# A change to a kernel

A Trainium2 kernel in raw Bass. Each change is traced through the code before it is run; then its result is given, and at the end why.

## The inputs

From the reference program:

~~~python
kernel_name = 'mk_flamingo_gated_d2_seqx_r8_3b70f5'
~~~

The reference program's inputs, by name, type and shape:

~~~text
x: float32 [32, 128, 128]
ctx_1024: float32 [32, 128, 128]
g_xattn: float32 [2]
g_ffn: float32 [2]
L0_xattn_ifgate_w: float32 [16, 384]
L0_xattn_ifgate_b: float32 [16]
L0_xattn_outnorm_w: float32 [128]
L0_ffn_W1: float32 [512, 128]
L0_ffn_b1: float32 [512]
L0_ffn_W2: float32 [128, 512]
L0_ffn_b2: float32 [128]
L1_ffn_gate_weight: float32 [8, 128]
L1_ffn_w1: float32 [8, 512, 128]
L1_ffn_b1: float32 [8, 512]
L1_ffn_w2: float32 [8, 128, 512]
L1_ffn_b2: float32 [8, 128]
~~~

## The kernel

This version passes the check below. Parts that the changes do not touch are left out, as marked.

~~~python
from contextlib import ExitStack
import concourse.bass as bass
import concourse.mybir as mybir
F32 = mybir.dt.float32
BF16 = mybir.dt.bfloat16
I32 = mybir.dt.int32
U32 = mybir.dt.uint32
ALU = mybir.AluOpType
ACT = mybir.ActivationFunctionType
AX = mybir.AxisListType.X
P = 128
B = 32
D = 128
NH, DH = 8, 16
HID = 512
NC = HID // P
E = 8
G4 = B // 4
TOK = B * P
KTH = 4 * 128 * 6
MAGIC = 12582912.0
BIG = 1e30
LN_EPS, NORM_EPS, BACKEND_EPS = 1e-5, 1e-6, 5e-5
GATE_CAP = 15.0
VW = DH + 1
RC = 32
CHUNKS = [(0, 32), (32, 32), (64, 32), (96, 16), (112, 16)]
NRC = len(CHUNKS)
R9 = 5 * 16
SHIFT = [31] + [29 - 2 * n for n in range(15)] + [0]
ROUNDS = len(SHIFT)
NS = 2
RW = P + 1
def program(nc, x, ctx_, g_x, g_f, if_w, if_b, on_w, a_w1, a_b1, a_w2, a_b2, gate_w, m_w1, m_b1, m_w2, m_b2, out):
    with ExitStack() as stack:
        def sb(name, shape, dt=F32):
            return stack.enter_context(nc.sbuf_tensor(name, shape, dt))
        def sem(name):
            return stack.enter_context(nc.semaphore(name))
        def dram(name, shape, dt):
            return nc.dram_tensor(name, shape, dt)
        xs = sb("xs", [P, B, D])
# ... lines 43 to 45 left out
        A = sb("A", [P, 16384])
        Bm = sb("Bm", [P, 14848])
        slab = sb("slab", [P, 2048])
        slab2 = sb("slab2", [P, 512])
        PS = stack.enter_context(nc.psum_tensor("PS", [P, 8, 512], F32))
# ... lines 51 to 69 left out
        xTsq = Bm[:, 1024:2048].rearrange("p (s t) -> p s t", s=2)
        dsq = Bm[:, 2048:6144].rearrange("p (b j) -> p b j", b=B)
        dist = Bm[:, 6144:10240].rearrange("p (b j) -> p b j", b=B)
        dring = A[:, 0:8192].rearrange("p (s r j) -> p s r j", s=2, r=RC)
        kb = A[:, 8192:16384].bitcast(BF16).rearrange("p (i j) -> p i j", i=P)
        rring = Bm[:, 0:2 * (RC + 1) * RW].rearrange("p (s r j) -> p s r j", s=2, r=RC + 1)
        o0 = 2 * (RC + 1) * RW
        r9 = Bm[:, o0:o0 + 9 * RW].rearrange("p (r j) -> p r j", r=9)
        o0 += 9 * RW
        ch_m = Bm[:, o0:o0 + 1024].rearrange("p (r j) -> p r j", r=8)
        ch_g = Bm[:, o0 + 1024:o0 + 2048].rearrange("p (r j) -> p r j", r=8)
        ch_k = Bm[:, o0 + 2048:o0 + 3072].rearrange("p (r j) -> p r j", r=8)
        ch_s = Bm[:, o0 + 3072:o0 + 4096].rearrange("p (r j) -> p r j", r=8)
        o0 += 4096
        ch_d = Bm[:, o0:o0 + 512].bitcast(BF16).rearrange("p (r j) -> p r j", r=8)
        scanmask = Bm[:, o0 + 512:o0 + 1024].bitcast(BF16).rearrange("p (r j) -> p r j", r=8)
        path = Bm[:, 0:4096].rearrange("p (b j) -> p b j", b=B)
        x4 = A[:, 0:4096].rearrange("p (b d) -> p b d", b=B)
        x4h = A[:, 4096:6144].bitcast(BF16)
        x4l = A[:, 6144:8192].bitcast(BF16)
        x4f = A[:, 8192:9216].rearrange("p (s t) -> p s t", s=2)
        hf = A[:, 9216:11264].rearrange("p (s t) -> p s t", s=4)
        hh = A[:, 11264:13312].bitcast(BF16).rearrange("p (s c t) -> p s c t", s=2, c=NC)
        hl = A[:, 13312:15360].bitcast(BF16).rearrange("p (s c t) -> p s c t", s=2, c=NC)
        w1h = xn_w1[:, 0:2048].bitcast(BF16).rearrange("p (e c t) -> p e c t", e=E, c=NC)
        w1l = xn_w1[:, 2048:4096].bitcast(BF16).rearrange("p (e c t) -> p e c t", e=E, c=NC)
        w2h = kT_w2[:, 0:2048].bitcast(BF16).rearrange("p (e c t) -> p e c t", e=E, c=NC)
        w2l = kT_w2[:, 2048:4096].bitcast(BF16).rearrange("p (e c t) -> p e c t", e=E, c=NC)
# ... lines 98 to 100 left out
        neg = sb("neg", [P, P], BF16)
        iota2 = sb("iota2", [P, P])
        ones = sb("ones", [P, P])
        selb = slab2[:, 0:256].bitcast(BF16).rearrange("p (k t) -> p k t", k=4)
# ... lines 105 to 144 left out
        ee = sb("ee", [B, P + 4])
        rowm = sb("rowm", [B, P])
        pathm = Bm[:, 4096:8192].rearrange("p (b j) -> p b j", b=B)
        hmm = sb("hmm", [P, 2, B])
# ... lines 149 to 162 left out
        d_dram = dram("d_scratch", (B, P, P), F32).ap()
        S = {n: sem(n) for n in (
            "pool_step", "dve_step", "act_step",
            "consts_made", "small_in", "b2_in", "small_turned", "small_kept", "tg_in_ready", "tg_ready",
            "csq_done", "bn_done", "ln_sqrt", "ln_done", "q_turned", "c_turned", "q_kept", "k_kept",
            "gates_summed", "gates_biased", "gates_capped", "nlf_ready", "cumsum_done", "a_ready", "a_turned",
            "m_ready", "m_turned", "m_tok_ready", "expnm_ready", "parts_ready", "mblk_ready", "vaug_ready",
            "kslot_ready", "qslot_ready", "ld_ready", "sc_ready", "exp_done", "prod_done", "av_done", "o_kept",
            "gain_ready", "norm_step", "onto_step", "osq_done", "osum_done", "osqrt_done", "x2_ready",
            "mm_ready", "mm_turned", "mm_global", "mm_spread", "scale_ready", "x_scaled", "xq_ready",
            "xq_turned", "xqT_kept", "aw_in", "w_scaled", "wq_ready", "wq_turned", "wq_kept",
            "ffn1_done", "gelu_done", "h_scaled", "hq_ready", "b2_added", "ffn2_done", "ffn2_added",
            "x3T_turned", "x3T_kept", "dsum_done", "dsq_ready", "dist_ready", "d_out", "row_done",
            "r9_in", "left_ready", "k_made", "k_cut", "k_in",
            "track_done", "e_turned", "e_kept", "path_ready", "expanded", "expanded_added",
            "raw_turned", "raw_kept", "w_split",
            "x4_turned", "x4_kept", "x4_split", "logits_done", "count_ready", "count_all", "gates_ready", "late_added", "bias_added", "gb_kept",
            "gt_turned", "gt_kept", "gb_done", "gb_added", "h_ready", "h_gelu", "h_high", "h_low_even", "h_low_odd", "y_ready",
            "y_added", "stored")}
        x_in = [sem(f"x_in{c}") for c in range(4)]
        ctx_in = [sem(f"ctx_in{c}") for c in range(4)]
        d_in = [sem(f"d_in{c}") for c in range(2)]
        raw_in = [sem(f"raw_in{c}") for c in range(2)]
        def bank(n, a=0, b=512):
            return PS[:, n, a:b]
        def bankb(n):
            return PS[:, n, 0:256].bitcast(BF16)
        def g4(ap, g):
            return ap[:, 4 * g:4 * g + 4]
        def four(ap):
            return ap.rearrange("p (k t) -> p k t", k=4)
        def rep(ap, n):
            return ap.unsqueeze(1).to_broadcast([ap.shape[0], n, ap.shape[1]])
        def heads(m):
            return oall[:, bass.ds(m * 4, 4), :].rearrange("p b (h w) -> p (b h) w", h=NH)
        def last(ap, n):
            return ap.unsqueeze(2).to_broadcast([ap.shape[0], ap.shape[1], n])
        def raw_load(pool, n):
            if n < E:
                dst, src = four(wraw[:, n % 2, :]), m_w1[n].rearrange("(c p) d -> p c d", c=NC)
            else:
                dst, src = wraw[:, n % 2, :], m_w2[n - E]
            pool.dma_start(dst, src).then_inc(raw_in[n % 2], 16)
        def steps_out(sp, c):
            first, rows = CHUNKS[c]
            h = rows // 4
            sp.wait_ge(S["k_cut"], c + 1)
            for q in range(4):
                sp.dma_start(kb[0:B, first + h * q:first + h * q + h], ch_d[32 * q:32 * q + 32, 0:h]).then_inc(S["k_in"], 16)
        def back_steps(dve, link, c):
            h = CHUNKS[c][1] // 4
            cm, cg, ck, cs_, cd = (v[:, 0:h] for v in (ch_m, ch_g, ch_k, ch_s, ch_d))
            dve.wait_ge(S["r9_in"], R9 * (c + 1))
            if c >= 1:
                dve.wait_ge(S["k_made"], c)
            link(dve.tensor_tensor(cm, r9[:, 0:h, 0:P], r9[:, 0:h, 1:RW], ALU.min))
            dve.tensor_tensor(cg, r9[:, 0:h, 0:P], r9[:, 0:h, 1:RW], ALU.is_le)
            dve.tensor_tensor(cm, r9[:, 1:h + 1, 0:P], cm, ALU.is_ge).then_inc(S["left_ready"], 1)
            if c == NRC - 1:
                dve.wait_ge(S["left_ready"], NRC)
                link(dve.tensor_tensor(ck, rep(iota2[:], h), cg, ALU.subtract))
                link(dve.tensor_tensor(ck, ck, cm, ALU.mult))
            else:
                dve.wait_ge(S["k_made"], c + 1)
            fl = lambda v: v.rearrange("p r j -> p (r j)")
            link(dve.tensor_tensor_scan(fl(cs_), fl(scanmask[:, 0:h]), fl(ck), 0.0, ALU.mult, ALU.max))
            if c >= 1:
                dve.wait_ge(S["k_in"], 64 * c)
            dve.tensor_copy(cd[:, :, 0:1], cs_[:, :, 0:1])
            dve.tensor_tensor(cd[:, :, 1:P], cs_[:, :, 1:P], cs_[:, :, 0:P - 1], ALU.subtract).then_inc(S["k_cut"], 1)
        block = stack.enter_context(nc.Block())
        @block.sync
        def _(sp):
            small = [(ifw_n, if_w), (ifb_b[:], if_b.partition_broadcast(P)),
                     (onw_b[:], on_w.partition_broadcast(P)),
                     (tgr[:, 0:2], g_x.partition_broadcast(P)), (tgr[:, 2:4], g_f.partition_broadcast(P)),
                     (ab1_n, a_b1.rearrange("(c p) -> c p", c=NC)), (ab2_b[:], a_b2.partition_broadcast(P)),
                     (gw_n, gate_w), (mb1_n, m_b1.rearrange("e (c p) -> (e c) p", c=NC))]
            for c in range(4):
                sp.dma_start(xs[:, 8 * c:8 * c + 8], x[8 * c:8 * c + 8].rearrange("b t d -> t b d")).then_inc(x_in[c], 16)
                sp.dma_start(cs[:, 8 * c:8 * c + 8], ctx_[8 * c:8 * c + 8].rearrange("b t d -> t b d")).then_inc(ctx_in[c], 16)
                if c == 0:
                    for dst, src in small:
                        sp.dma_start(dst, src).then_inc(S["small_in"], 16)
            sp.wait_ge(S["consts_made"], 1)
            for k in range(4):
                sp.dma_start(b2blk[8 * k:8 * k + 8, k, :], m_b2).then_inc(S["b2_in"], 16)
            sp.wait_ge(S["q_turned"], G4)
            sp.dma_start(w1n.rearrange("p (c d) -> p c d", c=NC), a_w1.rearrange("(c p) d -> p c d", c=NC)).then_inc(S["aw_in"], 16)
            sp.dma_start(w2n, a_w2).then_inc(S["aw_in"], 16)
            for g in range(G4):
                sp.wait_ge(S["dist_ready"], g + 1)
                sp.dma_start(d_dram[4 * g:4 * g + 4].rearrange("b i j -> i b j"), g4(dist, g)).then_inc(S["d_out"], 16)
            sp.wait_ge(S["d_out"], 16 * G4)
            for c in range(2):
                sp.dma_start(dring[0:B, c], d_dram[:, RC * c:RC * c + RC]).then_inc(d_in[c], 16)
            for c, (first, rows) in enumerate(CHUNKS):
                if c >= 1:
                    steps_out(sp, c - 1)
                    sp.wait_ge(S["left_ready"], c)
                sp.wait_ge(S["row_done"], first + rows)
                h = rows // 4
                above = rring[0:B, (c - 1) % 2, CHUNKS[c - 1][1]] if c else rring[0:B, 0, 0]
                sp.dma_start(r9[0:B, 0], above).then_inc(S["r9_in"], 16)
                for q in range(4):
                    lo = 0 if q else 1
                    sp.dma_start(r9[32 * q:32 * q + 32, lo:h + 1], rring[0:B, c % 2, h * q + lo:h * q + h + 1]).then_inc(S["r9_in"], 16)
                if c < 2:
                    sp.dma_start(dring[0:B, c], d_dram[:, RC * (c + 2):RC * (c + 3)]).then_inc(d_in[c], 16)
            steps_out(sp, NRC - 1)
            for blk in range(2 * NS):
                sp.wait_ge(S["bias_added"], blk + 1)
                sp.dma_start(out[4 * blk:4 * blk + 4].rearrange("b t d -> t b d"), g4(xs, blk)).then_inc(S["stored"], 16)
            with sp.Fori(2 * NS, G4) as blk:
                sp.wait_ge(S["y_added"], blk * E + (E + 2))
                sp.dma_start(out[bass.ds(blk * 4, 4)].rearrange("b t d -> t b d"),
                             xs[:, bass.ds(blk * 4, 4)]).then_inc(S["stored"], 16)
            sp.wait_ge(S["stored"], 16 * G4)
        @block.gpsimd
        def _(pool):
            steps = [0]
            def link(ins):
                steps[0] += 1
                ins.then_inc(S["pool_step"], 1)
                pool.wait_ge(S["pool_step"], steps[0])
# ... lines 288 to 294 left out
            pool.iota(hidx[:], [[1, 8]], base=0, channel_multiplier=0)
            pool.iota(iota2[:], [[2, P]], base=0, channel_multiplier=0, allow_small_or_imprecise_dtypes=True)
            pool.memset(mhalf[:], -0.5)
            link(pool.memset(b2blk[:], 0.0))
            line = [[1, P]]
            pool.affine_select(out=identf[:], in_=identf[:], compare_op=ALU.not_equal, fill=1.0, base=0, pattern=line, channel_multiplier=-1)
            pool.affine_select(out=identb[:], in_=identb[:], compare_op=ALU.not_equal, fill=1.0, base=0, pattern=line, channel_multiplier=-1)
            pool.affine_select(out=tri[:], in_=tri[:], compare_op=ALU.is_ge, fill=0.0, base=0, pattern=line, channel_multiplier=-1)
            pool.affine_select(out=neg[:], in_=neg[:], compare_op=ALU.is_ge, fill=-BIG, base=0, pattern=line, channel_multiplier=-1).then_inc(S["consts_made"], 1)
            for c in range(4):
                pool.wait_ge(ctx_in[c], 16)
# ... lines 306 to 310 left out
            def slot_keys(g, k):
                pool.wait_ge(S["sc_ready"], g * 8 + (2 * k + 2))
                pool.tensor_copy(kslot[:, k % 2, :], kT[:, bass.ds(g * 512 + k * P, P)]).then_inc(S["kslot_ready"], 1)
            def squares(m):
                pool.wait_ge(S["o_kept"], m * 8 + 10)
                o3 = heads(m)[:, :, 0:DH]
                pool.tensor_tensor(osq[:, bass.ds(m * 512, 512)].rearrange("p (m w) -> p m w", w=DH), o3, o3, ALU.mult).then_inc(S["osq_done"], 1)
            def chain(ins, m, i):
                ins.then_inc(S["onto_step"], 1)
                pool.wait_ge(S["onto_step"], m * 3 + i)
            def normed(m):
                pool.wait_ge(S["osum_done"], m + 1)
                t = osq[:, bass.ds(m * 512, 512)]
                f = fin[:, 1, bass.ds(m * 32, 32)]
                chain(pool.tensor_tensor(f, f, mhalf[:], ALU.pow), m, 1)
                chain(pool.tensor_tensor(t.rearrange("p (m w) -> p m w", w=DH), heads(m)[:, :, 0:DH], last(f, DH), ALU.mult), m, 2)
            def onto(m):
                t4 = four(osq[:, bass.ds(m * 512, 512)])
                chain(pool.tensor_tensor(t4, t4, rep(onw_b[:], 4), ALU.mult), m, 3)
                row = xs[:, bass.ds(m * 4, 4), :]
                pool.tensor_tensor(row, row, t4, ALU.add).then_inc(S["x2_ready"], 1)
# ... lines 332 to 343 left out
            pool.wait_ge(S["ln_done"], 2 * G4)
            pool.tensor_tensor(xs[:], xs[:], rep(ab2_b[:], B), ALU.add).then_inc(S["b2_added"], 1)
            raw_load(pool, 0)
            raw_load(pool, 1)
            pool.wait_ge(S["dsum_done"], G4)
            for n in range(2 * E):
                wh, wl = (w1h, w1l) if n < E else (w2h, w2l)
                pool.wait_ge(S["raw_kept"], n + 1)
                if n + 2 < 2 * E:
                    raw_load(pool, n + 2)
                src = four(wcp[:, n % 2, :])
                link(pool.tensor_scalar(wh[:, n % E], src, 1.0, 0.0, ALU.mult, ALU.add))
                pool.tensor_tensor(wl[:, n % E], src, wh[:, n % E], ALU.subtract).then_inc(S["w_split"], 1)
            link(pool.memset(scanmask, 1.0))
            link(pool.memset(scanmask[:, :, 0:1], 0.0))
            for c in range(NRC - 1):
                h = CHUNKS[c][1] // 4
                pool.wait_ge(S["left_ready"], c + 1)
                link(pool.tensor_tensor(ch_k[:, 0:h], rep(iota2[:], h), ch_g[:, 0:h], ALU.subtract))
                pool.tensor_tensor(ch_k[:, 0:h], ch_k[:, 0:h], ch_m[:, 0:h], ALU.mult).then_inc(S["k_made"], 1)
            for g in range(G4):
                pool.wait_ge(S["x4_kept"], g + 1)
                w = slice(512 * g, 512 * g + 512)
                pool.tensor_tensor(x4l[:, w], x4f[:, g % 2, :], x4h[:, w], ALU.subtract).then_inc(S["x4_split"], 1)
            def low(blk, e, c):
                pool.wait_ge(S["h_high"], blk * (E * NC) + (e * NC + c + 1))
                pool.tensor_tensor(hl[:, e % 2, c, :], hf[:, c, :], hh[:, e % 2, c, :], ALU.subtract)\
                    .then_inc(S["h_low_even" if c % 2 == 0 else "h_low_odd"], 1)
            with pool.Fori(0, NS) as blk:
                for e in range(E):
# ... lines 374 to 380 left out
        def _(act):
            steps = [0]
            def link(ins):
                steps[0] += 1
                ins.then_inc(S["act_step"], 1)
                act.wait_ge(S["act_step"], steps[0])
            def ln(n):
                for h in range(2):
                    act.wait_ge(S["bn_done"], 2 * n + h + 1)
                    act.activation(lnt[:, 5, 16 * h:16 * h + 16], lnt[:, 4, 16 * h:16 * h + 16], ACT.Sqrt, bias=cst[:, 0:1]).then_inc(S["ln_sqrt"], 1)
# ... lines 391 to 413 left out
                def keep(m):
                    act.wait_ge(S["av_done"], g * 8 + (m + 3))
                    o = 2 * VW * (m % 2)
                    own = PS[:, 6 + m % 2, o:o + 4 * 7 * VW].rearrange("p (j w) -> p j w", j=4)[:, :, 0:VW]
                    act.activation(oall[:, bass.ds(g * 4 + m // 2, 1), 4 * VW * (m % 2):4 * VW * (m % 2) + 4 * VW]
                                   .rearrange("p b (j w) -> p (b j) w", j=4), own, ACT.Copy).then_inc(S["o_kept"], 1)
# ... lines 420 to 453 left out
            for g in range(G4 + 1):
                if g < G4:
                    act.wait_ge(S["x3T_turned"], g + 1)
                    if g >= 2:
                        act.wait_ge(S["dsum_done"], g - 1)
                    act.activation(xT2[:, g % 2, :], bank(g % 2), ACT.Copy, scale=-2.0)
                    act.activation(xTsq[:, g % 2, :], bank(g % 2), ACT.Square).then_inc(S["x3T_kept"], 1)
                if g >= 1:
                    act.wait_ge(S["dsq_ready"], g)
                    act.activation(g4(dist, g - 1), g4(dsq, g - 1), ACT.Sqrt).then_inc(S["dist_ready"], 1)
            for n in range(2 * E):
                if n >= 2:
# ... lines 466 to 476 left out
            def gelu(blk, e):
                for c in range(NC):
                    act.wait_ge(S["h_ready"], blk * (E * NC) + (e * NC + c + 1))
                    act.wait_ge(S["h_low_even" if c % 2 == 0 else "h_low_odd"], blk * (2 * E) + (2 * e + c // 2 + 1))
                    b1 = small_t[:, 48 + e * NC + c:49 + e * NC + c]
                    act.activation(hf[:, c, :], bank(c), ACT.Gelu_apprx_tanh, bias=b1).then_inc(S["h_gelu"], 1)
            def keep_y(blk, e):
                act.wait_ge(S["y_ready"], blk * E + (e + 3))
                act.activation(ykept[:, bass.ds(blk * (512 * E) + e * 512, 512)], bank(4 + e % 2), ACT.Copy).then_inc(S["y_added"], 1)
# ... lines 486 to 505 left out
        def _(dve):
            steps = [0]
            def link(ins):
                steps[0] += 1
                ins.then_inc(S["dve_step"], 1)
                dve.wait_ge(S["dve_step"], steps[0])
            def ts(out, a, s1, s2, op0, op1=ALU.bypass):
                return dve.tensor_scalar(out, a, s1, s2, op0, op1)
            def ln_stats(n, h):
                w = slice(16 * h, 16 * h + 16)
                t = lambda k: lnt[:, k, w]
                dve.tensor_tensor(t(0), bns[:, w, 1], bns[:, w, 4], ALU.add)
                dve.tensor_tensor(t(1), bns[:, w, 1], bns[:, w, 4], ALU.subtract)
                link(dve.tensor_tensor(t(2), bns[:, w, 2], bns[:, w, 5], ALU.add))
                ts(t(3), t(0), 0.5, None, ALU.mult)
                link(dve.tensor_tensor(t(6), t(1), t(1), ALU.mult))
                link(ts(t(6), t(6), 0.25, None, ALU.mult))
                dve.scalar_tensor_tensor(out=t(4), in0=t(2), scalar=1.0 / D, in1=t(6), op0=ALU.mult, op1=ALU.add).then_inc(S["bn_done"], 1)
            def ln_scales(n, h):
                w = slice(16 * h, 16 * h + 16)
                dve.wait_ge(S["ln_sqrt"], 2 * n + h + 1)
                link(dve.reciprocal(lnt[:, 7, w], lnt[:, 5, w]))
            def ln_apply(h, src, dst):
                for b in range(16 * h, 16 * h + 16):
                    ins = ts(dst[:, b, :], src[:, b, :], lnt[:, 3, b:b + 1], lnt[:, 7, b:b + 1], ALU.subtract, ALU.mult)
                    if b % 4 == 3:
                        ins.then_inc(S["ln_done"], 1)
            def ln(n, src, dst, src_ready=None):
                for h in range(2):
                    for b in range(16 * h, 16 * h + 16):
                        if src_ready is not None:
                            src_ready(b)
                        ins = dve.bn_stats(bns[:, b, :], src[:, b, :])
                    link(ins)
                    ln_stats(n, h)
                for h in range(2):
                    ln_scales(n, h)
                    ln_apply(h, src, dst)
            def spread(n):
                dve.wait_ge(S["mm_turned"], n + 1)
                link(dve.tensor_reduce(gq[0:2, 0:1], PS[0:2, 7, 0:P], AX, ALU.max))
                ts(gq[0:2, 2:4], identf[0:2, 0:2], gq[0:2, 0:1], None, ALU.mult).then_inc(S["mm_global"], 1)
                dve.wait_ge(S["mm_spread"], n + 1)
                link(dve.tensor_copy(mm[:, 2:4], bank(7, P, P + 2)))
            def affine(o):
                q = lambda k: qs[:, o + k:o + k + 1]
                link(dve.tensor_tensor(q(0), mm[:, 2:3], mm[:, 3:4], ALU.add))
                link(ts(q(1), q(0), 1.0 / 255.0, 1e-8, ALU.mult, ALU.max))
                link(dve.reciprocal(q(0), q(1)))
                link(ts(q(2), q(0), mm[:, 3:4], MAGIC, ALU.mult, ALU.add))
                link(ts(q(2), q(2), MAGIC, -128.0, ALU.subtract, ALU.add))
                link(ts(q(2), q(2), -128.0, 127.0, ALU.max, ALU.min))
                ts(q(3), q(2), -1.0, MAGIC + 127.0, ALU.mult, ALU.add)
                link(ts(q(2), q(2), -1.0, MAGIC - 128.0, ALU.mult, ALU.add))
# ... lines 560 to 587 left out
            def x_here(b):
                if b % 8 == 0:
                    dve.wait_ge(x_in[b // 8], 16)
# ... lines 591 to 601 left out
            link(dve.scalar_tensor_tensor(out=wtmp[:, HID:2 * HID], in0=w2n, scalar=-1.0, in1=w2n, op0=ALU.mult, op1=ALU.max))
            dve.tensor_reduce(mm[:, 0:2], wtmp.rearrange("p (w c) -> p w c", w=2), AX, ALU.max).then_inc(S["mm_ready"], 1)
            dve.wait_ge(S["gates_summed"], 1)
            dve.tensor_tensor(pre, bank(4).rearrange("p (b w) -> p b w", b=B), rep(ifb_b[:], B), ALU.add).then_inc(S["gates_biased"], 1)
            spread(0)
            link(ts(qs[:, 0:2], mm[:, 2:4], 1.0 / 127.0, 1e-8, ALU.mult, ALU.max))
# ... lines 608 to 619 left out
            for g in range(G4):
                dve.tensor_tensor_scan(av[:, 1, g, :], av[:, 0, g, :], av[:, 0, g, :], -3e38, ALU.max, ALU.max).then_inc(S["m_ready"], 1)
            for j in range(2):
                dve.wait_ge(S["m_turned"], j + 1)
# ... lines 624 to 637 left out
            def weights_of(g, k, half):
                u = g * 8 + (2 * k + half)
                dve.wait_ge(S["exp_done"], u + 3)
                dve.wait_ge(S["sc_ready"], u + 5)
                dve.wait_ge(S["av_done"], u + 1)
                dve.tensor_tensor(smat[:, half, :].rearrange("p (j c) -> p j c", j=2),
                                  decay[:, half, :].rearrange("p (j c) -> p j c", j=2),
                                  PS[:, 2 + 2 * half:4 + 2 * half, 0:256], ALU.mult).then_inc(S["prod_done"], 1)
            def slot_queries(g, k):
                dve.wait_ge(S["sc_ready"], g * 8 + (2 * k + 2))
                for r in range(2):
                    ins = ts(qslot[:, k % 2, r], qT[:, bass.ds(g * 512 + k * P, P)], pm[:, r:r + 1], None, ALU.mult)
                ins.then_inc(S["qslot_ready"], 1)
            def divisors(m):
                f = lambda k: fin[:, k, bass.ds(m * 32, 32)]
                dve.wait_ge(S["o_kept"], m * 8 + 10)
                s3 = heads(m)[:, :, DH:VW]
                chain(dve.scalar_tensor_tensor(out=f(0).unsqueeze(2), in0=s3, scalar=-1.0, in1=s3, op0=ALU.mult, op1=ALU.max), m, 1)
                chain(dve.scalar_tensor_tensor(out=f(0), in0=f(0), scalar=4 * BACKEND_EPS,
                                              in1=expnm[:].rearrange("p b h -> p (b h)")[:, bass.ds(m * 32, 32)],
                                              op0=ALU.add, op1=ALU.max), m, 2)
                dve.scalar_tensor_tensor(out=f(2), in0=f(0), scalar=NORM_EPS, in1=f(0), op0=ALU.mult, op1=ALU.mult)
            def mean_squares(m):
                f = lambda k: fin[:, k, bass.ds(m * 32, 32)]
                dve.wait_ge(S["osq_done"], m + 1)
                chain(dve.tensor_reduce(f(1), osq[:, bass.ds(m * 512, 512)].rearrange("p (m w) -> p m w", w=DH), AX, ALU.add), m, 3)
                dve.scalar_tensor_tensor(out=f(1), in0=f(1), scalar=1.0 / DH, in1=f(2), op0=ALU.mult, op1=ALU.add).then_inc(S["osum_done"], 1)
            def x_stats(m):
                dve.wait_ge(S["x2_ready"], m + 1)
                for k in range(4):
                    dve.bn_stats(bns[:].rearrange("p b s -> p (b s)")[:, bass.ds(m * 24 + 6 * k, 6)],
                                 xs[:].rearrange("p b d -> p (b d)")[:, bass.ds(m * 512 + P * k, P)])
            def x_range(m, w):
                op = ALU.max if w == 0 else ALU.min
                return dve.tensor_reduce(hmm[:, w, bass.ds(m * 4, 4)], xs[:, bass.ds(m * 4, 4), :], AX, op)
            def chain(ins, m, i):
                ins.then_inc(S["norm_step"], 1)
                dve.wait_ge(S["norm_step"], m * 3 + i)
# ... lines 676 to 680 left out
            def group(g, norm=True, stats=True, more=True):
# ... lines 682 to 693 left out
                if not norm:
                    dve.wait_ge(S["w_scaled"], 1)
                    link(ts(wtmp, wtmp, MAGIC - 127.0, MAGIC + 127.0, ALU.max, ALU.min))
                    ts(wqb, wtmp, MAGIC, None, ALU.subtract).then_inc(S["wq_ready"], 1)
                weights_of(g, 2, 0)
                slot_queries(g, 3)
# ... lines 700 to 739 left out
            link(ts(hmm[:, 1, :], hmm[:, 1, :], -1.0, None, ALU.mult))
            dve.tensor_reduce(mm[:, 0:2], hmm[:], AX, ALU.max).then_inc(S["mm_ready"], 1)
            ln_apply(0, xs, xn)
            spread(1)
# ... lines 744 to 750 left out
            for c in range(4):
                v = xn_w1[:, 1024 * c:1024 * c + 1024]
                dve.wait_ge(S["x_scaled"], c + 1)
                link(ts(v, v, qs[:, affine_x + 2:affine_x + 3], qs[:, affine_x + 3:affine_x + 4], ALU.max, ALU.min))
                ts(xq[:, 1024 * c:1024 * c + 1024], v, MAGIC, None, ALU.subtract).then_inc(S["xq_ready"], 1)
            for nb in range(G4):
                dve.wait_ge(S["gelu_done"], NC * (nb + 1))
# ... lines 758 to 770 left out
            def add2(nb):
                dve.wait_ge(S["ffn2_done"], nb + 1)
                dve.scalar_tensor_tensor(out=g4(xs, nb), in0=four(bank(nb % 2)), scalar=qs[:, 13:14], in1=g4(xs, nb),
                                         op0=ALU.mult, op1=ALU.add).then_inc(S["ffn2_added"], 1)
            dve.wait_ge(S["b2_added"], 1)
            for nb in range(G4):
                v = hid[:, :, 512 * nb:512 * nb + 512]
                dve.wait_ge(S["h_scaled"], nb + 1)
                link(ts(v, v, qs[:, affine_h + 2:affine_h + 3], qs[:, affine_h + 3:affine_h + 4], ALU.max, ALU.min))
                ts(hq[:, :, 512 * nb:512 * nb + 512], v, MAGIC, None, ALU.subtract).then_inc(S["hq_ready"], 1)
                if nb >= 1:
                    add2(nb - 1)
# ... lines 783 to 785 left out
            for g in range(G4):
                dve.wait_ge(S["dsum_done"], g + 1)
                for k in range(4):
                    ins = ts(dsq[:, 4 * g + k, :], bank(2 + g % 2, P * k, P * k + P), aa[:, 4 * g + k:4 * g + k + 1], 0.0, ALU.add, ALU.max)
                ins.then_inc(S["dsq_ready"], 1)
            dve.wait_ge(S["d_out"], 16 * G4)
            rr = Bm[0:B, 0:2 * (RC + 1) * RW]
            link(dve.memset(rr, BIG))
            link(dve.memset(rring[0:B, 0, 0, 0:1], 0.0))
            dve.memset(ee[:], 2.0 * (P - 1))
            for c, (first, rows) in enumerate(CHUNKS):
                if c >= 2:
                    dve.wait_ge(S["r9_in"], R9 * (c - 1))
                for r in range(rows):
                    i = first + r
                    if i % RC == 0:
                        dve.wait_ge(d_in[i // RC % 2], 16 * (i // (2 * RC) + 1))
                    if c >= 1 and r == rows // 2:
                        back_steps(dve, link, c - 1)
                    if r:
                        above = rring[0:B, c % 2, r]
                    else:
                        above = rring[0:B, (c - 1) % 2, CHUNKS[c - 1][1]] if c else rring[0:B, 0, 0]
                    link(dve.tensor_tensor(rowm[:], above[:, 1:RW], above[:, 0:P], ALU.min))
                    dve.tensor_tensor_scan(rring[0:B, c % 2, r + 1, 1:RW], rowm[:], dring[0:B, i // RC % 2, i % RC], BIG, ALU.min, ALU.add)\
                        .then_inc(S["row_done"], 1)
                    dve.wait_ge(S["row_done"], i + 1)
            back_steps(dve, link, NRC - 1)
            for i in reversed(range(P)):
                if i == P - 1:
                    dve.wait_ge(S["k_in"], 64 * NRC)
                dve.scalar_tensor_tensor(out=rowm[:], in0=iota2[0:B], scalar=ee[:, i + 1:i + 2], in1=kb[0:B, i, :],
                                         op0=ALU.is_le, op1=ALU.mult, accum_out=ee[:, i:i + 1]).then_inc(S["track_done"], 1)
                dve.wait_ge(S["track_done"], P - i)
            dve.wait_ge(S["e_turned"], 1)
            link(dve.tensor_copy(eT[:], bank(0, 0, 2 * B).rearrange("p (w b) -> p w b", w=2)))
            def path_of(g):
                for b in range(4 * g, 4 * g + 4):
                    ins = ts(pathm[:, b, :], iota2[:], eT[:, 1, b:b + 1], None, ALU.is_le)
                link(ins)
                for b in range(4 * g, 4 * g + 4):
                    ins = dve.scalar_tensor_tensor(out=path[:, b, :], in0=iota2[:], scalar=eT[:, 0, b:b + 1], in1=pathm[:, b, :],
                                                   op0=ALU.is_ge, op1=ALU.mult)
                ins.then_inc(S["path_ready"], 1)
            def add_expanded(g):
                dve.wait_ge(S["expanded"], g + 1)
                dve.scalar_tensor_tensor(out=g4(xs, g), in0=four(bank(1 + g % 2)), scalar=tg[:, 1:2], in1=g4(xs, g),
                                         op0=ALU.mult, op1=ALU.add).then_inc(S["expanded_added"], 1)
            def stats(g):
                dve.wait_ge(S["expanded_added"], g + 1)
                for b in range(4 * g, 4 * g + 4):
                    ins = dve.bn_stats(bns[:, b, :], xs[:, b, :])
                return ins
            path_of(0)
            for g in range(1, 6):
# ... lines 841 to 868 left out
            def count(k):
                return dve.tensor_scalar(selw[:, k, :], lgf, cand[:, k:k + 1].bitcast(F32), None, ALU.is_lt, ALU.add, accum_out=sel[:, k:k + 1])
            def round_start(n):
                w = 3 if 0 < n < ROUNDS - 1 else 1
                if n:
                    link(dve.scalar_tensor_tensor(out=cand[:, 0:w], in0=digit[:, 0:w], scalar=SHIFT[n], in1=key.to_broadcast([P, w]),
                                                  op0=ALU.logical_shift_left, op1=ALU.bitwise_xor))
                for k in range(w):
                    ins = count(k)
                ins.then_inc(S["count_ready"], 1)
            def round_end(n):
                dve.wait_ge(S["count_all"], n + 1)
                if n == 0:
                    link(ts(sel[:, 4:5], bank(7, 0, 1), KTH - 1.0, None, ALU.is_gt))
                    link(dve.copy_predicated(key, sel[:, 4:5].bitcast(U32), ones32))
                    return
                w = 1 if n == ROUNDS - 1 else 3
                link(dve.tensor_scalar(sel[:, 8:8 + w], bank(7, 0, w), KTH - 1.0, None, ALU.is_le, ALU.add, accum_out=sel[:, 4:5]))
                link(ts(step, sel[:, 4:5], float(1 << SHIFT[n]), None, ALU.mult))
                link(dve.tensor_tensor(key, key, step, ALU.bitwise_xor))
            def gates():
                link(dve.scalar_tensor_tensor(out=gts, in0=lg, scalar=key.bitcast(F32), in1=lg, op0=ALU.is_ge, op1=ALU.mult))
                ts(gts, gts, tg[:, 3:4], None, ALU.mult).then_inc(S["gates_ready"], 1)
            def parts(blk, e):
                search = isinstance(blk, int) and blk < NS
                for c in range(NC):
# ... lines 895 to 900 left out
                    if not search and c % 2:
                        dve.wait_ge(S["h_high"], blk * (E * NC) + (e * NC + c + 1))
                        dve.tensor_tensor(hl[:, e % 2, c, :], hf[:, c, :], hh[:, e % 2, c, :], ALU.subtract).then_inc(S["h_low_odd"], 1)
                if search:
                    round_end(blk * E + e)
                    round_start(blk * E + e + 1)
            def gated_sum(blk, e):
                dve.wait_ge(S["y_ready"], blk * E + (e + 3))
                dve.wait_ge(S["y_added"], blk * E + (e + 2))
                for k in range(4):
                    row = xs[:].rearrange("p b d -> p (b d)")[:, bass.ds(blk * 512 + k * P, P)]
                    gate = gts.rearrange("p b e -> p (b e)")[:, bass.ds(blk * (4 * E) + (k * E + e), 1)]
                    ins = dve.scalar_tensor_tensor(out=row, in0=bank(4 + e % 2, P * k, P * k + P), scalar=gate, in1=row,
                                                   op0=ALU.mult, op1=ALU.add)
                ins.then_inc(S["y_added"], 1)
            def late_sum(blk, e):
                for k in range(4):
                    if e:
                        dve.wait_ge(S["late_added"], blk * (4 * E) + (4 * (e - 1) + k + 1 - 4 * E * NS))
                    row = xs[:].rearrange("p b d -> p (b d)")[:, bass.ds(blk * 512 + (k * P - 512 * NS), P)]
                    gate = gts.rearrange("p b e -> p (b e)")[:, bass.ds(blk * (4 * E) + (k * E + e - 4 * E * NS), 1)]
                    kept = ykept[:, bass.ds(blk * (512 * E) + (e * 512 + k * P - 512 * E * NS), P)]
                    dve.scalar_tensor_tensor(out=row, in0=kept, scalar=gate, in1=row,
                                             op0=ALU.mult, op1=ALU.add).then_inc(S["late_added"], 1)
            def bias_sum(blk):
                rows = slice(512 * blk, 512 * blk + 512) if isinstance(blk, int) else bass.ds(blk * 512, 512)
                row = xs[:].rearrange("p b d -> p (b d)")[:, rows]
                return dve.tensor_tensor(row, row, gbias[:, rows], ALU.add)
# ... lines 929 to 964 left out
        def _(pe):
            def spread(n):
                pe.wait_ge(S["mm_ready"], n + 1)
                pe.transpose(PS[0:2, 7, 0:P], mm[:, 0:2], identf[:]).then_inc(S["mm_turned"], 1)
                pe.wait_ge(S["mm_global"], n + 1)
                pe.matmul(bank(7, P, P + 2), ones[0:2, :], gq[0:2, 2:4], start=True, stop=True).then_inc(S["mm_spread"], 1)
# ... lines 971 to 1020 left out
            with pe.Fori(0, G4) as g:
                def weigh(k, half):
                    u = g * 8 + (2 * k + half)
                    pe.wait_ge(S["prod_done"], u + 3)
                    pe.wait_ge(S["o_kept"], u + 1)
                    for j in range(4):
                        v6 = vaug[:, bass.ds(g * 4 + k, 1), 2 * VW * half:2 * VW * half + 6 * VW].rearrange("p b w -> p (b w)")
                        ins = pe.matmul(bank(6 + half, 6 * VW * j, 6 * VW * (j + 1)), smat[:, half, P * j:P * j + P], v6, start=True, stop=True)
                    ins.then_inc(S["av_done"], 1)
                for k in range(4):
                    for half in range(2):
# ... lines 1032 to 1035 left out
                        pe.matmul(bank(half), av_part[:, 0].rearrange("p g t -> p (g t)")[:, bass.ds(g * P, P)],
                                  bmask[:, k, 4 * half:4 * half + 4, :].rearrange("p h t -> p (h t)"), start=False, stop=False)
                        pe.matmul(bank(half), identb[:], rep(neg[:], 4), start=False, stop=True).then_inc(S["ld_ready"], 1)
                        pe.wait_ge(S["prod_done"], u + 1)
                        if half == 0:
# ... lines 1041 to 1085 left out
            for g in range(G4 + 1):
                if g < G4:
                    pe.wait_ge(S["ln_done"], 2 * G4 + g + 1)
                    if g >= 2:
                        pe.wait_ge(S["x3T_kept"], g - 1)
                    for k in range(4):
                        ins = pe.transpose(bank(g % 2, P * k, P * k + P), xn[:, 4 * g + k, :], identf[:])
                    ins.then_inc(S["x3T_turned"], 1)
                if g >= 1:
                    m = g - 1
                    pe.wait_ge(S["x3T_kept"], m + 1)
                    if m >= 2:
                        pe.wait_ge(S["dsq_ready"], m - 1)
                    pe.matmul(bank(2 + m % 2), ones[:], xTsq[:, m % 2, :], start=True, stop=False)
                    for k in range(4):
                        b = 4 * m + k
                        ins = pe.matmul(bank(2 + m % 2, P * k, P * k + P), kT[:, P * b:P * b + P], xT2[:, m % 2, P * k:P * k + P],
                                        start=False, stop=(k == 3))
                    ins.then_inc(S["dsum_done"], 1)
            for n in range(2 * E):
                pe.wait_ge(raw_in[n % 2], 16 * (n // 2 + 1))
# ... lines 1107 to 1138 left out
            def hidden(blk, e):
                xw = slice(512 * blk, 512 * blk + 512) if isinstance(blk, int) else bass.ds(blk * 512, 512)
                for c in range(NC):
                    pe.wait_ge(S["h_gelu"], blk * (E * NC) + (e * NC + c + 1))
                    pe.matmul(bank(c), w1h[:, e, c, :], x4h[:, xw], start=True, stop=False)
                    pe.matmul(bank(c), w1h[:, e, c, :], x4l[:, xw], start=False, stop=False)
                    pe.matmul(bank(c), w1l[:, e, c, :], x4h[:, xw], start=False, stop=True).then_inc(S["h_ready"], 1)
                    if isinstance(blk, int) and c == 1 and blk * E + e < ROUNDS:
                        counts(blk * E + e)
            def outputs(blk, e):
                pe.wait_ge(S["y_added"], blk * E + (e + 1))
                for c in range(NC):
                    pe.wait_ge(S["h_low_even" if c % 2 == 0 else "h_low_odd"], blk * (2 * E) + (2 * e + c // 2 + 3))
                    for k in range(4):
                        o = bank(4 + e % 2, P * k, P * k + P)
                        t = slice(P * k, P * k + P)
                        pe.matmul(o, hh[:, e % 2, c, t], w2h[:, e, c, :], start=(c == 0 and k == 0), stop=False, skip_group_check=True)
                        pe.matmul(o, hh[:, e % 2, c, t], w2l[:, e, c, :], start=False, stop=False, skip_group_check=True)
                        ins = pe.matmul(o, hl[:, e % 2, c, t], w2h[:, e, c, :], start=False, stop=(c == NC - 1), skip_group_check=True)
                ins.then_inc(S["y_ready"], 1)
            def counts(n):
                w = 1 if n in (0, ROUNDS - 1) else 3
                pe.wait_ge(S["count_ready"], n + 1)
                pe.matmul(bank(7, 0, w), ones[:], sel[:, 0:w], start=True, stop=True).then_inc(S["count_all"], 1)
            def gated_bias(e):
                if e - 1 < G4:
                    if e >= 2:
                        pe.wait_ge(S["gt_kept"], e - 1)
                    pe.transpose(PS[0:32, 6, 0:P], gts[:, 4 * e - 4:4 * e, :].rearrange("p b e -> p (b e)"), identf[:]).then_inc(S["gt_turned"], 1)
                if e >= 2:
                    if e >= 3:
                        pe.wait_ge(S["gb_kept"], e - 2)
                    pe.matmul(bank(7), gtT[:, (e - 2) % 2, :], b2blk[:].rearrange("p k d -> p (k d)"), start=True, stop=True).then_inc(S["gb_done"], 1)
# ... lines 1172 to 1197 left out
_INS = ['x', 'ctx_1024', 'g_xattn', 'g_ffn', 'L0_xattn_ifgate_w', 'L0_xattn_ifgate_b', 'L0_xattn_outnorm_w', 'L0_ffn_W1',
        'L0_ffn_b1', 'L0_ffn_W2', 'L0_ffn_b2', 'L1_ffn_gate_weight', 'L1_ffn_w1', 'L1_ffn_b1', 'L1_ffn_w2', 'L1_ffn_b2']
_OUTS = [((32, 128, 128), 'float32')]
def kernel(**inputs):
# ... lines 1202 to 1207 left out
    for name in _INS:
        a = _np.ascontiguousarray(inputs[name])
        arrays[f"in_{name}_dram"] = a
        args.append(nc.dram_tensor(f"in_{name}_dram", a.shape, _mybir.dt.from_np(a.dtype), kind="ExternalInput").ap())
    for i, (shape, dtype) in enumerate(_OUTS):
        dt = _mybir.dt.from_np(_np.dtype(dtype))
        args.append(nc.dram_tensor(f"out_{i}_dram", shape, dt, kind="ExternalOutput").ap())
# ... lines 1215 to 1219 left out
~~~

## The check

Each version is built for the chip and then run in the instruction-level simulator with its race detector on. The run must end, and the outputs must be finite and agree with the reference within bounds. A version can fail by a data race, a semaphore race, a deadlock, NaN or inf, wrong values, a read of memory that it has not written, or a refusal by the build. The simulator fills memory that was never written with NaN and refuses most reads of bytes that still belong to an earlier tile.

## Change 1, to the kernel above

~~~diff
--- before.py
+++ after.py
@@ -27,6 +27,11 @@
 CHUNKS = [(0, 32), (32, 32), (64, 32), (96, 16), (112, 16)]
 NRC = len(CHUNKS)
 R9 = 5 * 16
+MIN, DIAG, LEFT, SCAN, CUT = range(5)
+PLACE_0 = 7
+BACK = [sum(5 * rows // 4 for _, rows in CHUNKS[:c]) for c in range(NRC)]
+LEFT_DONE = [BACK[c] + 3 * CHUNKS[c][1] // 4 for c in range(NRC - 1)] + [BACK[-1] + 3]
+CUT_DONE = [BACK[c] + 5 * CHUNKS[c][1] // 4 for c in range(NRC - 1)] + [BACK[-1] + 6 + CHUNKS[-1][1] // 4]
 SHIFT = [31] + [29 - 2 * n for n in range(15)] + [0]
 ROUNDS = len(SHIFT)
 NS = 2
@@ -79,10 +84,9 @@
         ch_m = Bm[:, o0:o0 + 1024].rearrange("p (r j) -> p r j", r=8)
         ch_g = Bm[:, o0 + 1024:o0 + 2048].rearrange("p (r j) -> p r j", r=8)
         ch_k = Bm[:, o0 + 2048:o0 + 3072].rearrange("p (r j) -> p r j", r=8)
-        ch_s = Bm[:, o0 + 3072:o0 + 4096].rearrange("p (r j) -> p r j", r=8)
-        o0 += 4096
+        ch_s = Bm[:, o0 + 3072:o0 + 3072 + 8 * RW].rearrange("p (r j) -> p r j", r=8)
+        o0 += 3072 + 8 * RW
         ch_d = Bm[:, o0:o0 + 512].bitcast(BF16).rearrange("p (r j) -> p r j", r=8)
-        scanmask = Bm[:, o0 + 512:o0 + 1024].bitcast(BF16).rearrange("p (r j) -> p r j", r=8)
         path = Bm[:, 0:4096].rearrange("p (b j) -> p b j", b=B)
         x4 = A[:, 0:4096].rearrange("p (b d) -> p b d", b=B)
         x4h = A[:, 4096:6144].bitcast(BF16)
@@ -172,8 +176,8 @@
             "mm_ready", "mm_turned", "mm_global", "mm_spread", "scale_ready", "x_scaled", "xq_ready",
             "xq_turned", "xqT_kept", "aw_in", "w_scaled", "wq_ready", "wq_turned", "wq_kept",
             "ffn1_done", "gelu_done", "h_scaled", "hq_ready", "b2_added", "ffn2_done", "ffn2_added",
-            "x3T_turned", "x3T_kept", "dsum_done", "dsq_ready", "dist_ready", "d_out", "row_done",
-            "r9_in", "left_ready", "k_made", "k_cut", "k_in",
+            "x3T_turned", "x3T_kept", "dsum_done", "dsq_ready", "dist_ready", "d_out", "row_done", "rowm_done",
+            "r9_in", "back_done", "k_made", "k_in",
             "track_done", "e_turned", "e_kept", "path_ready", "expanded", "expanded_added",
             "raw_turned", "raw_kept", "w_split",
             "x4_turned", "x4_kept", "x4_split", "logits_done", "count_ready", "count_all", "gates_ready", "late_added", "bias_added", "gb_kept",
@@ -206,30 +210,54 @@
         def steps_out(sp, c):
             first, rows = CHUNKS[c]
             h = rows // 4
-            sp.wait_ge(S["k_cut"], c + 1)
+            sp.wait_ge(S["back_done"], CUT_DONE[c])
             for q in range(4):
                 sp.dma_start(kb[0:B, first + h * q:first + h * q + h], ch_d[32 * q:32 * q + 32, 0:h]).then_inc(S["k_in"], 16)
-        def back_steps(dve, link, c):
+        def back(dve, c, stage, q0, q1):
             h = CHUNKS[c][1] // 4
-            cm, cg, ck, cs_, cd = (v[:, 0:h] for v in (ch_m, ch_g, ch_k, ch_s, ch_d))
-            dve.wait_ge(S["r9_in"], R9 * (c + 1))
-            if c >= 1:
-                dve.wait_ge(S["k_made"], c)
-            link(dve.tensor_tensor(cm, r9[:, 0:h, 0:P], r9[:, 0:h, 1:RW], ALU.min))
-            dve.tensor_tensor(cg, r9[:, 0:h, 0:P], r9[:, 0:h, 1:RW], ALU.is_le)
-            dve.tensor_tensor(cm, r9[:, 1:h + 1, 0:P], cm, ALU.is_ge).then_inc(S["left_ready"], 1)
-            if c == NRC - 1:
-                dve.wait_ge(S["left_ready"], NRC)
-                link(dve.tensor_tensor(ck, rep(iota2[:], h), cg, ALU.subtract))
-                link(dve.tensor_tensor(ck, ck, cm, ALU.mult))
+            q = slice(q0, q1)
+            end = c == NRC - 1
+            def after(stage):
+                dve.wait_ge(S["back_done"], BACK[c] + (stage if end else stage * h + q0) + 1)
+            if stage == MIN:
+                if q0 == 0:
+                    dve.wait_ge(S["r9_in"], R9 * (c + 1))
+                    if c >= 1:
+                        dve.wait_ge(S["k_made"], c)
+                ins = dve.tensor_tensor(ch_m[:, q], r9[:, q0:q1, 0:P], r9[:, q0:q1, 1:RW], ALU.min)
+            elif stage == DIAG:
+                ins = dve.tensor_tensor(ch_g[:, q], r9[:, q0:q1, 0:P], r9[:, q0:q1, 1:RW], ALU.is_le)
+            elif stage == LEFT:
+                after(MIN)
+                ins = dve.tensor_tensor(ch_m[:, q], r9[:, q0 + 1:q1 + 1, 0:P], ch_m[:, q], ALU.is_ge)
+            elif stage == SCAN:
+                if not end:
+                    dve.wait_ge(S["k_made"], c + 1)
+                ks = ch_k[:, q].rearrange("p r j -> p (r j)")
+                ins = dve.tensor_tensor_scan(ch_s[:, q, 1:RW].rearrange("p r j -> p (r j)"), ks, ks, 0.0, ALU.max, ALU.max)
             else:
-                dve.wait_ge(S["k_made"], c + 1)
-            fl = lambda v: v.rearrange("p r j -> p (r j)")
-            link(dve.tensor_tensor_scan(fl(cs_), fl(scanmask[:, 0:h]), fl(ck), 0.0, ALU.mult, ALU.max))
-            if c >= 1:
-                dve.wait_ge(S["k_in"], 64 * c)
-            dve.tensor_copy(cd[:, :, 0:1], cs_[:, :, 0:1])
-            dve.tensor_tensor(cd[:, :, 1:P], cs_[:, :, 1:P], cs_[:, :, 0:P - 1], ALU.subtract).then_inc(S["k_cut"], 1)
+                if end:
+                    dve.wait_ge(S["back_done"], CUT_DONE[c] - 1)
+                else:
+                    after(SCAN)
+                if c >= 1:
+                    dve.wait_ge(S["k_in"], 64 * c)
+                ins = dve.tensor_tensor(ch_d[:, q], ch_s[:, q, 1:RW], ch_s[:, q, 0:P], ALU.subtract)
+            ins.then_inc(S["back_done"], 1)
+        def back_part(dve, c, n):
+            h = CHUNKS[c][1] // 4
+            each = 1 if CHUNKS[c + 1][1] == RC else 2
+            n -= PLACE_0
+            first, wait = 3 * h // each, 3 * h // (1 + each)
+            for k in range(each):
+                if 0 <= n < first:
+                    m = each * n + k
+                elif first + wait <= n:
+                    m = each * (n - wait) + k
+                else:
+                    return
+                if m < 5 * h:
+                    back(dve, c, m // h, m % h, m % h + 1)
         block = stack.enter_context(nc.Block())
         @block.sync
         def _(sp):
@@ -258,8 +286,7 @@
                 sp.dma_start(dring[0:B, c], d_dram[:, RC * c:RC * c + RC]).then_inc(d_in[c], 16)
             for c, (first, rows) in enumerate(CHUNKS):
                 if c >= 1:
-                    steps_out(sp, c - 1)
-                    sp.wait_ge(S["left_ready"], c)
+                    sp.wait_ge(S["back_done"], LEFT_DONE[c - 1])
                 sp.wait_ge(S["row_done"], first + rows)
                 h = rows // 4
                 above = rring[0:B, (c - 1) % 2, CHUNKS[c - 1][1]] if c else rring[0:B, 0, 0]
@@ -267,6 +294,8 @@
                 for q in range(4):
                     lo = 0 if q else 1
                     sp.dma_start(r9[32 * q:32 * q + 32, lo:h + 1], rring[0:B, c % 2, h * q + lo:h * q + h + 1]).then_inc(S["r9_in"], 16)
+                if c >= 1:
+                    steps_out(sp, c - 1)
                 if c < 2:
                     sp.dma_start(dring[0:B, c], d_dram[:, RC * (c + 2):RC * (c + 3)]).then_inc(d_in[c], 16)
             steps_out(sp, NRC - 1)
@@ -354,11 +383,10 @@
                 src = four(wcp[:, n % 2, :])
                 link(pool.tensor_scalar(wh[:, n % E], src, 1.0, 0.0, ALU.mult, ALU.add))
                 pool.tensor_tensor(wl[:, n % E], src, wh[:, n % E], ALU.subtract).then_inc(S["w_split"], 1)
-            link(pool.memset(scanmask, 1.0))
-            link(pool.memset(scanmask[:, :, 0:1], 0.0))
+            pool.memset(ch_s[:, :, 0:1], 0.0)
             for c in range(NRC - 1):
                 h = CHUNKS[c][1] // 4
-                pool.wait_ge(S["left_ready"], c + 1)
+                pool.wait_ge(S["back_done"], LEFT_DONE[c])
                 link(pool.tensor_tensor(ch_k[:, 0:h], rep(iota2[:], h), ch_g[:, 0:h], ALU.subtract))
                 pool.tensor_tensor(ch_k[:, 0:h], ch_k[:, 0:h], ch_m[:, 0:h], ALU.mult).then_inc(S["k_made"], 1)
             for g in range(G4):
@@ -800,17 +828,36 @@
                     i = first + r
                     if i % RC == 0:
                         dve.wait_ge(d_in[i // RC % 2], 16 * (i // (2 * RC) + 1))
-                    if c >= 1 and r == rows // 2:
-                        back_steps(dve, link, c - 1)
+                    if c >= 1 and r == rows - 1:
+                        dve.wait_ge(S["r9_in"], R9 * c)
                     if r:
                         above = rring[0:B, c % 2, r]
                     else:
                         above = rring[0:B, (c - 1) % 2, CHUNKS[c - 1][1]] if c else rring[0:B, 0, 0]
-                    link(dve.tensor_tensor(rowm[:], above[:, 1:RW], above[:, 0:P], ALU.min))
+                    dve.tensor_tensor(rowm[:], above[:, 1:RW], above[:, 0:P], ALU.min).then_inc(S["rowm_done"], 1)
+                    if c >= 1:
+                        back_part(dve, c - 1, 2 * r)
+                    dve.wait_ge(S["rowm_done"], i + 1)
                     dve.tensor_tensor_scan(rring[0:B, c % 2, r + 1, 1:RW], rowm[:], dring[0:B, i // RC % 2, i % RC], BIG, ALU.min, ALU.add)\
                         .then_inc(S["row_done"], 1)
+                    if c >= 1:
+                        back_part(dve, c - 1, 2 * r + 1)
                     dve.wait_ge(S["row_done"], i + 1)
-            back_steps(dve, link, NRC - 1)
+                if c >= 1:
+                    for n in range(2 * rows, 8 * RC):
+                        back_part(dve, c - 1, n)
+            c = NRC - 1
+            h = CHUNKS[c][1] // 4
+            for stage in (MIN, DIAG, LEFT):
+                back(dve, c, stage, 0, h)
+            dve.wait_ge(S["back_done"], LEFT_DONE[c])
+            dve.tensor_tensor(ch_k[:, 0:h], rep(iota2[:], h), ch_g[:, 0:h], ALU.subtract).then_inc(S["back_done"], 1)
+            dve.wait_ge(S["back_done"], LEFT_DONE[c] + 1)
+            dve.tensor_tensor(ch_k[:, 0:h], ch_k[:, 0:h], ch_m[:, 0:h], ALU.mult).then_inc(S["back_done"], 1)
+            dve.wait_ge(S["back_done"], LEFT_DONE[c] + 2)
+            for q in range(h):
+                back(dve, c, SCAN, q, q + 1)
+            back(dve, c, CUT, 0, h)
             for i in reversed(range(P)):
                 if i == P - 1:
                     dve.wait_ge(S["k_in"], 64 * NRC)
~~~

### Trace

**Step 1. The hunks in order.**
- Constants: `MIN..CUT`, `PLACE_0 = 7`, `BACK`, `LEFT_DONE`, `CUT_DONE`.
- Views: `ch_s` becomes 8 rows of `RW` = 129 words, `ch_d` moves up 8 words, `scanmask` is gone.
- Semaphores: `left_ready` and `k_cut` go; `rowm_done` and `back_done` come.
- `steps_out` waits on `CUT_DONE[c]`. `back_steps` becomes `back` and `back_part` (the placement, one row per instruction).
- SP: the r9 gate uses `LEFT_DONE[c - 1]`; `steps_out(sp, c - 1)` moves after the r9 loads.
- Pool: one memset of `ch_s[:, :, 0:1]` replaces two of `scanmask`; its loop waits on `LEFT_DONE[c]`.
- DVE: from row chunk 1 on, back work sits between the two operations of each row and after the second, with a leftover loop, a tail for chunk 4, and an `r9_in` wait at `r == rows - 1`.

**Step 2. Constants.** 5*rows//4 is 40, 40, 40, 20, 20. `BACK` = [0, 40, 80, 120, 140]. `LEFT_DONE` = [24, 64, 104, 132, 143]. `CUT_DONE` = [40, 80, 120, 140, 150]. The tail increments 3 (MIN, DIAG, LEFT), 2 (subtract, mult), 4 scans and 1 CUT, which is 10, so 150 is reached. The tail CUT waits for 149, all four scans. The numbers agree.

**Step 3. Does `back_part` issue every m once, in order?**
- c=0 and c=1: each=1, h=8, first=24, wait=12. Shifted n 0..23 gives m 0..23; n 36..51 gives m 24..39. Raw n is 7..30 and 43..58, inside 0..63 of a 32-row chunk.
- c=2: each=2, first=12, wait=8. Shifted 0..11 gives m 0..23; 20..27 gives 24..39. Raw n ends at 34, while a 16-row chunk offers 0..31. The leftover loop `range(2 * rows, 8 * RC)` supplies 32..34; later n fail `m < 5 * h`.
- c=3: h=4, first=6, wait=4. Shifted 0..5 gives m 0..11; 10..13 gives 12..19. All fit.
- n below 7 is negative and returns.

Each of chunks 0 to 3 makes exactly 5h increments, so `BACK` is right at each start.

**Step 4. Dependencies inside the stages.** LEFT for q waits for BACK+q+1, the increment of MIN q, before reading `ch_m[:, q]`. CUT for q waits for BACK+3h+q+1, the increment of SCAN q. With h=8, c=1: LEFT 0 waits 41, CUT 0 waits 65, CUT 7 waits 72; the increments are the 41st, 65th and 72nd. Only DVE raises `back_done`, and the Trainium skill page on PSUM calls its queue strict FIFO, so a count names its instructions. The tail's LEFT waits 141, its subtract 143, its mult 144, its scans 145. Every same-engine read after write has a wait.

**Step 5. Ownership between DVE and Pool.** MIN 0 of chunk c waits `k_made` ≥ c, so Pool has finished reading `ch_m` and `ch_g` of chunk c-1 before they are rewritten. Pool waits `LEFT_DONE[c]` before reading them. Does Pool overwrite `ch_k` while SCAN of c-1 still reads it? `LEFT_DONE[c]` exceeds `CUT_DONE[c-1]` (64 against 40), so those scans are complete. SCAN waits `k_made` ≥ c+1. In the tail, `k_made` ≥ 4 precedes the DVE write of `ch_k`. No gap here.

**Step 6. The r9 buffer and the ring.** SP overwrites r9 for chunk c after `LEFT_DONE[c-1]`, when all MIN, DIAG and LEFT reads are done. MIN 0 waits R9*(c+1): 80, 160, 240, 320, 400, five DMAs of 16 each. The next group of five is held by that chunk's LEFT count, so partial completions of a later chunk cannot fill an earlier wait.

Slot reuse: the `above` DMA of chunk 1 reads slot 0, index 32. Chunk 2 writes index 32 at r=31. At chunk 2's start the printed wait is R9*1, which does not cover chunk 1's DMA. MIN 0 in row 3 waits for 160, and `dve.wait_ge(S["r9_in"], R9 * c)` at r=31 waits for 160 again. Chunks 3 and 4 write only indices 1..16, and chunk 3's start wait of 160 covers chunk 1's ring reads. The ring is safe.

**Step 7. Can the moved `steps_out` close a cycle?** SP trip c needs LEFT of c-1 (issued during row chunk c), the rows of chunk c, then CUT of c-1. CUT of c-1 waits `k_in` ≥ 64*(c-1), raised by `steps_out(c-2)` in trip c-1, whose needs are earlier rows and CUT of c-2. In trip 1 the dring refill follows CUT of chunk 0 and row 64; DVE needs it only at i=96, with `d_in[1]` ≥ 32. In trip 4, chunk 3's CUT is in row chunk 4, before the tail. The tail's MIN needs 400, issued after `back_done` 132 and row 128. The tail's CUT needs 256, from `steps_out(3)` after 140. There is no cycle.

**Step 8. `ch_d` and `kb`.** CUT writes `ch_d` only after `k_in` ≥ 64*c, the full count of all earlier copies. SP reads it after `CUT_DONE[c]`, every row. Final `k_in` is 320 = 64*NRC before traceback.

**Step 9. Layout.** 2*33*129 = 8514; r9 ends at 9675; `ch_m`, `ch_g`, `ch_k` end at 12747; `ch_s` ends at 12747+1032 = 13779; `ch_d` ends at 14291, below 14848. No views within this group overlap. The dist range ends at 10240, and DVE and SP write this area after `d_out`.

**Step 10. Who writes `ch_s` column 0 before CUT reads it?** Pool's memset has no `link`. CUT follows SCAN, which waits `k_made`, raised by a later Pool instruction. The skill's GPSIMD page says a core starts N+1 after finishing its share of N and that completion needs all eight cores, so that increment also means the memset has landed. The scans write 1:RW only and never spoil the column. The memset follows all weight splits, including `raw_kept` ≥ 16, and `dsum_done` ≥ 8. Aliases of Bm in lines 51 to 69 are left out and cannot be named.

**Step 11. Values of the scan.** Before, state restarted at each row through the zero mask. Now each instruction has one row and initial 0.0, giving max(max(k, state), k), the running maximum from 0. A first element of -1 (row 0: 0 ≤ BIG gives `ch_g` = 1) becomes 0 in both forms. CUT subtracts the previous column; for j=0 it subtracts the zero column, equal to the old copy. Differences are integers up to 254, exact in BF16.

**Step 12. Operand form.** `ch_s[:, q, 1:RW]` has pitch 129 and width 128, which would not merge over several rows. Is `(r j)` legal? Every SCAN call has one row, and `v6` in the printed code flattens a length-1 dimension over a partial width likewise. Inputs are SBUF tensors at the same start partition.

**Step 13. Row recurrence.** `rowm` increments `rowm_done` to i+1, the scan waits for i+1, and the next rowm write waits for `row_done` i+1. The back work between touches neither `rowm` nor the ring. `link` counters stay consistent because each counts its own calls.

**Step 14. Weighing.** No printed line yields a fault. The riskiest new access is chunk 2's ring write at index 32 against chunk 1's `above` DMA, closed by `dve.wait_ge(S["r9_in"], R9 * c)`; next is the unlinked `ch_s` memset, closed through `k_made`. The remaining doubt is the omitted aliases. The forecast is that the version will pass.

Verdict before the run: it passes the check (chance of passing: 88 in 100).

### Result

The version passed the check.

## Why change 1 passed

A near version deadlocked:

~~~text
DeadlockException: Deadlock detected!
simulate(): machine quiescent with 68 timeline(s) still parked — deadlock:
  core 0 I-1065: parked on SemWait { wait: SyncWait { sync_type: semaphore, id: 111, ant_name: Some("bn_done"), wait_mode: sem_ge_imm, wait_value: Some(7), wait_reg: None }, receive_overhead_ns: 8 }
  core 0 I-136: parked on SemWait { wait: SyncWait { sync_type: semaphore, id: 177, ant_name: Some("back_done"), wait_mode: sem_ge_imm, wait_value: Some(120), wait_reg: None }, receive_overhead_ns: 0 }
[cut]
~~~

From that version to this one:

~~~diff
--- before.py
+++ after.py
@@ -29,4 +29,5 @@
 R9 = 5 * 16
 MIN, DIAG, LEFT, SCAN, CUT = range(5)
+PLACE_0 = 7
 BACK = [sum(5 * rows // 4 for _, rows in CHUNKS[:c]) for c in range(NRC)]
 LEFT_DONE = [BACK[c] + 3 * CHUNKS[c][1] // 4 for c in range(NRC - 1)] + [BACK[-1] + 3]
@@ -246,11 +247,16 @@
         def back_part(dve, c, n):
             h = CHUNKS[c][1] // 4
-            n -= 8
-            pause = 3 * h // 2
-            if 0 <= n < 3 * h:
-                back(dve, c, n // h, n % h, n % h + 1)
-            elif 3 * h + pause <= n < 5 * h + pause:
-                n -= pause
-                back(dve, c, n // h, n % h, n % h + 1)
+            each = 1 if CHUNKS[c + 1][1] == RC else 2
+            n -= PLACE_0
+            first, wait = 3 * h // each, 3 * h // (1 + each)
+            for k in range(each):
+                if 0 <= n < first:
+                    m = each * n + k
+                elif first + wait <= n:
+                    m = each * (n - wait) + k
+                else:
+                    return
+                if m < 5 * h:
+                    back(dve, c, m // h, m % h, m % h + 1)
         block = stack.enter_context(nc.Block())
         @block.sync
@@ -838,7 +844,8 @@
                         back_part(dve, c - 1, 2 * r + 1)
                     dve.wait_ge(S["row_done"], i + 1)
+                if c >= 1:
+                    for n in range(2 * rows, 8 * RC):
+                        back_part(dve, c - 1, n)
             c = NRC - 1
-            for n in range(2 * CHUNKS[c][1], 2 * CHUNKS[c][1] + 16):
-                back_part(dve, c - 1, n)
             h = CHUNKS[c][1] // 4
             for stage in (MIN, DIAG, LEFT):
~~~

The fragile place is the 16-row chunk, where chunk 2's 40 back operations (h=8) meet only 2*16 = 32 slots between the row operations. `BACK`, `LEFT_DONE` and `CUT_DONE` are absolute counts on `back_done`, so every operation must be issued before the next chunk's counts can be reached.

The near version ran chunk 2's first 24 operations at raw n 8..31. Its 16 SCAN and CUT operations belonged at n 44..59, which a 16-row chunk never reaches, and its only leftover loop served chunk 3. Traced by hand, `back_done` stood at 104. Chunk 3's four MIN and four DIAG raised it to 112, and its first LEFT then waited for 121 on the DVE. SP stood in `steps_out(sp, 2)`, waiting for `CUT_DONE[2]` = 120. The message shows a wait for `back_done` 120. That this is SP's wait is likely, since no engine is named.

Here `each` = 2 places the operations at n 7..18 and 27..34, and `for n in range(2 * rows, 8 * RC)` issues n 32..34, so the count reaches 120. The deciding rule comes from the code: a wait for a count needs that many issued increments. The message confirms the park.

The trace in hindsight. The forecast was right. Step 3 decided it: it counted m for each chunk, found that chunk 2 runs to raw n 34 against 0..31 offered, and named the leftover loop that issues the last ones. Step 7 then excluded a cycle. Step 14 ranked the ring write at index 32 as riskiest, whereas the near version failed on the issue count of step 3. Steps 9, 10 and 14 left the aliases of Bm in left-out lines open; the pass settles these for the simulator only. The chip was not run.

To carry over. When work is spread over numbered slots between other instructions and later waits use absolute counts, count the slots of the shortest chunk and check that every leftover operation is issued before the next chunk's counts are awaited.
